# A change to a kernel

A Trainium2 kernel in raw Bass. Each change is traced through the code before it is run; then its result is given, and at the end why.

## The inputs

The reference program's inputs, by name, type and shape:

~~~text
x: float32 [1, 1024, 128]
ctx_1024: float32 [1, 6404, 128]
L0_attn_norm_w: float32 [128]
L0_attn_op_w: float32 [128, 128]
L0_attn_op_b: float32 [128]
L0_attn_f_in_w: float32 [514, 64]
L0_attn_f_conv_w: float32 [384, 4]
L0_attn_f_conv_b: float32 [384]
L0_attn_f_dt_bias: float32 [2]
L0_attn_f_A_log: float32 [2]
L0_attn_f_D: float32 [2]
L0_attn_f_gnorm_w: float32 [128]
L0_attn_f_outp_w: float32 [64, 128]
L0_attn_b_in_w: float32 [514, 64]
L0_attn_b_conv_w: float32 [384, 4]
L0_attn_b_conv_b: float32 [384]
L0_attn_b_dt_bias: float32 [2]
L0_attn_b_A_log: float32 [2]
L0_attn_b_D: float32 [2]
L0_attn_b_gnorm_w: float32 [128]
L0_attn_b_outp_w: float32 [64, 128]
L0_xattn_gamma_media: float32 [128]
L0_xattn_beta_media: float32 [128]
L0_xattn_gamma_lat: float32 [128]
L0_xattn_beta_lat: float32 [128]
L0_xattn_Wq: float32 [128, 1024]
L0_xattn_bq: float32 [1024]
L0_xattn_Wkv: float32 [128, 2048]
L0_xattn_bkv: float32 [2048]
L0_xattn_Wo: float32 [1024, 128]
L0_xattn_bo: float32 [128]
L0_ffn_ln_gamma: float32 [128]
L0_ffn_ln_beta: float32 [128]
L0_ffn_router_w: float32 [128, 8]
L0_ffn_gate_up_w: float32 [8, 128, 1024]
L0_ffn_down_w: float32 [8, 512, 128]
L0_ffn_shared_gate_up_w: float32 [128, 256]
L0_ffn_shared_down_w: float32 [128, 128]
~~~

## The kernel

This version passes the check below. Parts that the changes do not touch are left out, as marked.

~~~python
import numpy as np
from contextlib import ExitStack
import concourse.bass as bass
from concourse import mybir
F32, F16, U32 = mybir.dt.float32, mybir.dt.float16, mybir.dt.uint32
ACT, ALU, AX = mybir.ActivationFunctionType, mybir.AluOpType, mybir.AxisListType
P = 128
D = 128
T = 1024
TC = T // P
CTX = 6404
CC = CTX // P
LEFT = CTX - CC * P
HD = 64
H = 8
E, F, FS = 8, 512, 128
EPS = 1e-5
NCH = 1 + TC + CC
LAT0, CTX0 = 1, 1 + TC
QB = 512
NBLK = H * T // QB
ZS, AS, AHS = 16.0, 64.0, 16.0
SSC = ZS * AS
LIFT = 8 * float(np.log(2))
XS, WS, HS = 16.0, 64.0, 4.0
# ... lines 26 to 29 left out
TAIL = LOOP0 + 6 * LOOPN
KB = 15
KB_LEFT, KB_LAT = 12, 13
NU = KB * 4
UNITS_HEAD = [0, 2, 2, 2, 2, 2, 2]
# ... lines 35 to 41 stand in the diff
    def __init__(self, i, k):
        self.i, self.k = i, k
# ... lines 44 to 49 left out
def after(eng, s, n):
    if not (isinstance(n, int) and n == 0):
        eng.wait_ge(s, n)
def layer(nc, a, out):
    ctx = ExitStack()
    with ctx:
        def sb(name, shape, dt=F32):
            return ctx.enter_context(nc.sbuf_tensor(name, shape, dt))
        sems = {}
        def sem(name):
            sems[name] = ctx.enter_context(nc.semaphore(name))
            return sems[name]
        def carve(arena):
            at = [0]
            def take(shape, dt=F32, p=P):
                n = int(np.prod(shape))
                words = n if dt != F16 else (n + 1) // 2
                v = arena[0:p, at[0]:at[0] + words]
                at[0] += words
                assert at[0] <= arena.shape[1], (at[0], arena.shape)
                if dt != F32:
                    v = v.bitcast(dt)
                if len(shape) > 1:
                    names = "abcde"[:len(shape)]
                    v = v.rearrange(f"p ({' '.join(names)}) -> p {' '.join(names)}",
                                    **{k: s for k, s in zip(names, shape)})
                return v
            return take
        PS = ctx.enter_context(nc.psum_tensor("PS", [P, 8, 512], F32))
        z_arena = sb("z_arena", [P, 4 * NCH * P // 2])
        take = carve(z_arena)
# ... lines 81 to 93 stand in the diff
        take = carve(p_arena)
        Phi, Plo = take([3, 2 * QB], F16), take([3, 2 * QB], F16)
        P32 = take([2, 2 * QB])
        U_sb = take([2, QB])
        take = carve(p_arena)
# ... lines 99 to 102 left out
        take = carve(a_arena)
        take([4 * QB // 2])
        Wkv, Wo = take([2 * H * D]), take([H, D])
        take = carve(a_arena)
        A = take([4, 4, QB], F16)
        w_arena = sb("w_arena", [P, 15744])
        take = carve(w_arena)
        GUhi, GUlo = take([E, 2 * F], F16), take([E, 2 * F], F16)
        DNhi, DNlo = take([E, 4, D], F16), take([E, 4, D], F16)
        SGhi, SGlo = take([2 * FS], F16), take([2 * FS], F16)
        SDhi, SDlo = take([D], F16), take([D], F16)
        stage = take([2, 2 * F + 4 * D])
        take = carve(w_arena)
# ... lines 116 to 127 left out
        take = carve(ah_arena)
        AHhi, AHlo = take([H, 2, D], F16), take([H, 2, D], F16)
# ... lines 130 to 136 stand in the diff
        take = carve(m_arena)
# ... lines 138 to 143 stand in the diff
        Tm = sb("Tm", [P, 2, P])
        zer = sb("zer", [P, P])
# ... lines 146 to 150 left out
        st6 = sb("st6", [P, CC + 1, 6])
        mv = sb("mv", [P, CC + 1, 2])
        rs = sb("rs", [P, 4, CC + 1])
# ... lines 154 to 157 left out
        iota8 = sb("iota8", [P, E])
        rw = sb("rw", [P, E])
        rt = sb("rt", [P, 6, TC])
        V = {n: vecs[:, i:i + 1] for i, n in enumerate(
# ... lines 162 to 164 left out
        ld_x, ld_iw, ld_nd, ld_mw, ld_aw, ld_ctx, ld_fv = sem("ld_x"), sem("ld_iw"), sem("ld_nd"), sem("ld_mw"), sem("ld_aw"), [sem(f"ld_ctx{i}") for i in range(3)], sem("ld_fv")
        ld_st = [sem("ld_st0"), sem("ld_st1")]
        stage_used = sem("stage_used")
# ... lines 168 to 185 left out
        zt_lo_v = sem("zt_lo_v")
        bsel_ready, ld_b = sem("bsel_ready"), sem("ld_b")
        t_ready, wt_ps, wt_sb, ah_ps, ah_sb = sem("t_ready"), sem("wt_ps"), sem("wt_sb"), sem("ah_ps"), sem("ah_sb")
        ah_f32, ah_lo = sem("ah_f32"), sem("ah_lo")
        a_ps, a_hi, a_lo, r0_done = sem("a_ps"), sem("a_hi"), sem("a_lo"), sem("r0_done")
        mx_done, mx_read, m_col, m_neg, m_row = sem("mx_done"), sem("mx_read"), sem("m_col"), sem("m_neg"), sem("m_row")
        row_sum, row_hi, row_lo = sem("row_sum"), sem("row_hi"), sem("row_lo")
        qk_done, hi_ready, p32_ready, lo_ready = sem("qk_done"), sem("hi_ready"), sem("p32_ready"), sem("lo_ready")
# ... lines 194 to 203 stand in the diff
        def bcast_row(v, n):
            return v.rearrange("(o d) -> o d", o=1).to_broadcast([n, v.shape[0]])
        def col(v):
            return v.rearrange("(d o) -> d o", o=1)
        def loads(eng, s, pairs):
            for dst, src in pairs:
                eng.dma_start(dst, src).then_inc(s, 16)
# ... lines 211 to 213 left out
        for q, m in enumerate(dirs):
            lo, hi = HD * q, HD * q + HD
# ... lines 216 to 236 left out
        N_FV = 16 * len(fv)
        xr = a["x"][0].rearrange("(c p) d -> p c d", p=P)
        outr = out[0].rearrange("(c p) d -> p c d", p=P)
# ... lines 240 to 262 left out
        def _(sp):
# ... lines 264 to 278 left out
            for e in range(E + 1):
                if e >= 2:
                    sp.wait_ge(stage_used, NPART * (e - 1))
                b = stage[:, e % 2]
                if e < E:
                    sp.dma_start(b[:, 0:2 * F], a["gate_up_w"][e]).then_inc(ld_st[e % 2], 16)
                    sp.dma_start(b[:, 2 * F:].rearrange("p (i d) -> p i d", i=4),
                                 a["down_w"][e].rearrange("(i p) d -> p i d", p=P)).then_inc(ld_st[e % 2], 16)
                else:
                    sp.dma_start(b[:, 0:2 * FS], a["shared_gate_up_w"]).then_inc(ld_st[e % 2], 16)
# ... lines 289 to 295 stand in the diff
            g = nc.gpsimd
            n = [0]
            def settle(ins):
                n[0] += 1
                ins.then_inc(pool_step, 1)
                pool.wait_ge(pool_step, n[0])
# ... lines 302 to 361 left out
            for e in range(E + 1):
                pool.wait_ge(ld_st[e % 2], 32 * (e // 2) + 32)
                pairs = (GUhi[:, e], GUlo[:, e], DNhi[:, e], DNlo[:, e]) if e < E else (SGhi, SGlo, SDhi, SDlo)
                for k, (src, hi, lo) in enumerate(stage_parts(e % 2, pairs)):
                    n_piece = NPART * e + k + 1
                    g.tensor_scalar(src, src, WS, 0.0, ALU.mult, ALU.add).then_inc(w_scaled, 1)
                    pool.wait_ge(w_scaled, n_piece)
# ... lines 369 to 384 stand in the diff
            def root(k):
                act.wait_ge(sq_in, k)
                s.activation(rs[:, 1, :], rs[:, 0, :], ACT.Sqrt).then_inc(sq_out, 1)
            act.wait_ge(ld_x, 16)
            for c in range(TC):
                if c:
                    act.wait_ge(ss_x, c)
                s.activation(junk, x_sb[:, c, :], ACT.Square, accum_out=ssx[:, c:c + 1]).then_inc(ss_x, 1)
# ... lines 393 to 471 left out
            def weights(j, st):
# ... lines 473 to 478 left out
                s.activation(Phi[:, r % 3, 0:w], ps, ACT.Exp, scale=1 / SSC).then_inc(hi_ready, 1)
                if not early(j, st, 2):
                    act.wait_ge(lo_ready, g - 1)
                s.activation(P32[:, r % 2, 0:w], ps, ACT.Exp, scale=1 / SSC).then_inc(p32_ready, 1)
            def evac(j):
                act.wait_ge(pv_done, NS * j + NS)
# ... lines 485 to 493 stand in the diff
                    for k in range(6):
                        weights(j, Turn(i, k))
                for st in range(TAIL, NS):
# ... lines 497 to 502 stand in the diff
            a_high(1)
            s.activation(rt[:, 5, 0:1], iota8[:, 0:1], ACT.Exp)
            block_act(0, first=True)
# ... lines 506 to 551 stand in the diff
            n = [0]
            def settle(ins):
                n[0] += 1
                ins.then_inc(dve_step, 1)
                dve.wait_ge(dve_step, n[0])
            def inv_root(k, w, var, mul=1.0, add=EPS):
                v.tensor_scalar(rs[:, 0, 0:w], var, mul, add, ALU.mult, ALU.add).then_inc(sq_in, 1)
                dve.wait_ge(sq_in, k)
                dve.wait_ge(sq_out, k)
                settle(v.reciprocal(rs[:, 3, 0:w], rs[:, 1, 0:w]))
                settle(v.tensor_tensor(rs[:, 1, 0:w], rs[:, 3, 0:w], rs[:, 3, 0:w], ALU.mult))
                settle(v.tensor_tensor(rs[:, 1, 0:w], rs[:, 1, 0:w], rs[:, 0, 0:w], ALU.mult))
                settle(v.tensor_scalar(rs[:, 1, 0:w], rs[:, 1, 0:w], -0.5, 1.5, ALU.mult, ALU.add))
                settle(v.tensor_tensor(rs[:, 3, 0:w], rs[:, 3, 0:w], rs[:, 1, 0:w], ALU.mult))
# ... lines 566 to 704 left out
            def norm_stats(t, k):
                for c in range(TC):
                    last = v.bn_stats(st6[:, c, :], t[:, c, :])
                settle(last)
                for c in range(TC):
                    last = v.bn_aggr(mv[:, c, :], st6[:, c, :])
                settle(last)
                inv_root(k, TC, mv[:, 0:TC, 1])
            def norm_rows(dst, src):
                for c in range(TC):
                    last = v.tensor_scalar(dst[:, c, :], src[:, c, :], mv[:, c, 0:1], rs[:, 3, c:c + 1],
                                           ALU.subtract, ALU.mult)
                return last
# ... lines 718 to 750 left out
            def max_row(b):
# ... lines 752 to 756 left out
                pair = A[0:1, b % 4].rearrange("p (g k) n -> p g k n", g=2)
# ... lines 758 to 761 left out
            def low(j, st):
# ... lines 763 to 765 left out
                v.tensor_tensor(Plo[:, r % 3, 0:w], P32[:, r % 2, 0:w], Phi[:, r % 3, 0:w],
                                ALU.subtract).then_inc(lo_ready, 1)
            def project_acc(b, k):
                o = PS[:, 7 - k].rearrange("p (i n) -> p i n", n=256)
                dve.wait_ge(o_ps, 2 * b + k + 1)
                v.reciprocal(rden[:, 2 * k:2 * k + 2].unsqueeze(2), o[:, :, D:D + 1]).then_inc(o_rd, 1)
                dve.wait_ge(o_rd, 2 * b + k + 1)
                for i in range(2):
                    t = b // H * 4 + 2 * k + i
# ... lines 775 to 781 stand in the diff
                        for _ in range(UNITS_HEAD[st]):
# ... lines 783 to 788 stand in the diff
                        if maxes:
                            for _ in range(UNITS_TURN[k]):
                                unit_max(NU * b + 16 * i + (12 + u), u % 2, 4 * i + u // 4, u % 4)
                                u += 1
                        low(j, Turn(i, k))
                if maxes:
                    max_column(b)
                for st in range(TAIL, NS):
                    low(j, st)
                    if st == TAIL and maxes:
# ... lines 799 to 804 stand in the diff
            for pair in range(NU // 2):
                dve.wait_ge(mx_done, 2 * pair + 2)
# ... lines 807 to 814 left out
            block_dve(0, first=True)
# ... lines 816 to 860 stand in the diff
                    dve.wait_ge(f_silu, u + (1 - RING))
                lim = 10.0 * XS * WS
                v.tensor_scalar(gcl[:, k % RING], PS[:, k % 2], lim, -lim, ALU.min, ALU.max).then_inc(f_clip, 1)
            def hidden(u, k):
                dve.wait_ge(f_silu, u + 1)
                dve.wait_ge(f_up, u + 1)
                if not (isinstance(u, int) and u < RING):
                    dve.wait_ge(f_hi, u + (1 - RING))
# ... lines 869 to 911 stand in the diff
            def mm(o, l, r, start=True, stop=True):
                return t.matmul(o, l, r, start=start, stop=stop)
            pe.wait_ge(consts, 1)
            for c in range(TC):
                pe.wait_ge(xs_ready, c + 1)
                for q in range(2):
                    at = c if q == 0 else TC - 1 - c
# ... lines 919 to 1091 left out
            def unit_product(bank, kb, i, ring):
                static = isinstance(kb, int)
                latent = static and kb >= KB_LAT
                w = 2 * P if static and kb == KB_LEFT else QB
                at = LAT0 * P + (kb - KB_LAT) * QB if latent else kb * QB + CTX0 * P
# ... lines 1097 to 1106 left out
            def project(b, k):
                pe.wait_ge(u_evac, b + 1)
                for i in range(2):
                    for g in range(2):
                        at = (2 * k + i) * P
                        last = mm(PS[:, 7 - k, 256 * i:256 * i + D + 2], U_sb[:, g, at:at + P], VO[:, b % H, g, :],
                                  start=g == 0, stop=g == 1)
# ... lines 1114 to 1120 stand in the diff
                for st in range(LOOP0):
                    units = list(range(u, u + UNITS_HEAD[st])) if maxes else []
# ... lines 1123 to 1137 left out
                            pe.wait_ge(u_evac, j)
                        values_high(lagged, lag)
# ... lines 1140 to 1145 stand in the diff
                        units = list(range(u, u + UNITS_TURN[k])) if maxes else []
                        u += UNITS_TURN[k]
# ... lines 1148 to 1159 left out
                for st in range(TAIL, NS):
                    scores(j, st, ring, 0)
# ... lines 1162 to 1167 stand in the diff
                        if maxes:
# ... lines 1169 to 1209 left out
            block_pe(0, first=True)
# ... lines 1211 to 1278 stand in the diff
    "L0_xattn_beta_lat": "beta_lat", "L0_xattn_Wq": "Wq", "L0_xattn_bq": "bq", "L0_xattn_Wkv": "Wkv",
# ... lines 1280 to 1300 left out
~~~

## The check

Each version is built for the chip and then run in the instruction-level simulator with its race detector on. The run must end, and the outputs must be finite and agree with the reference within bounds. A version can fail by a data race, a semaphore race, a deadlock, NaN or inf, wrong values, a read of memory that it has not written, or a refusal by the build. The simulator fills memory that was never written with NaN and refuses most reads of bytes that still belong to an earlier tile. The race detector takes semaphore waits and drains, with what follows from them, as order. Queue order serves between TensorE's matmuls and transposes, except in the row-tile case below; on another engine it does not order a compute instruction's write after an earlier compute instruction's read, whatever the distance. It also counts as data races, when nothing orders them, two engines on one PSUM bank and 32-partition quadrant, reads included; two matmuls from different row tiles of one tiling mode into one bank and quadrant; and two Pool instructions in which different Q7 cores both read or both write the same 16 partitions, the cores being counted from each operand's start partition. A wait on an engine's compute instruction covers its earlier compute instructions. Most reads of SBUF or PSUM bytes last written under another tensor's name are refused, padding included.

## Change 1, to the kernel above

~~~diff
--- before.py
+++ after.py
@@ -35,7 +35,30 @@
 UNITS_TURN = [3, 3, 3, 3, 2, 2]
 RING = 4
 NPART = 6
-TILES = [([2], [3]), ([], []), ([], [4]), ([], [5]), ([6], [7]), ([], []), ([], [0]), ([], [1])]
+HT = TC // 2
+UNITS = 1 + 4 * E
+def unit_of(half, e, i):
+    return UNITS * half + 1 + 4 * e + i
+def tile_of(half, e, t):
+    if half:
+        return 42 + 4 * e + t
+    return 4 + 4 * e + t if isinstance(e, int) and e == 0 else 9 + t if isinstance(e, int) and e == 1 else 6 + 4 * e + t
+def shared_tile(half, t):
+    return 38 * half + t
+TURNED, ROUTED = 8, 13
+NTILES = tile_of(1, E - 1, HT - 1) + 1
+ALL_TILES = range(HT)
+def tiles_at(half, e, i):
+    plain = {0: ([("own", -2, 2)], [("own", -2, 3)]), 1: ([], []), 2: ([], [("own", -1, 0)]), 3: ([], [("own", -1, 1)])}
+    first = {(0, 0): {0: ([], []), 2: ([("shared", 0, 0)], [("shared", 0, 1)]), 3: ([("shared", 0, 2)], [("shared", 0, 3)])},
+             (0, 1): {0: ([], [])},
+             (0, 2): {1: ([], [("turned", 0, 0)])},
+             (0, 3): {1: ([], [("routed", 0, 0)])},
+             (1, 0): {0: ([], []), 1: ([], [("other", E - 1, 0)]), 2: ([], [("other", E - 1, 1)]),
+                      3: ([("other", E - 1, 2)], [("other", E - 1, 3)])},
+             (1, 1): {0: ([("shared", 0, 0)], [("shared", 0, 1)]), 1: ([("shared", 0, 2)], [("shared", 0, 3)])}}
+    return first.get((half, e) if isinstance(e, int) else None, {}).get(i, plain[i])
+BEFORE_SHARED = ([("other", E - 2, 2)], [("other", E - 2, 3)])
 def is_latent(chunk):
     return LAT0 <= chunk < CTX0
 class Turn:
@@ -81,13 +104,12 @@
         Zhi, Zlo = take([NCH, P], F16), take([NCH, P], F16)
         ZThi, ZTlo = take([NCH * P], F16), take([NCH * P], F16)
         take = carve(z_arena)
-        xfT = take([T])
-        xfhi, xflo = take([T], F16), take([T], F16)
+        xfT_1 = take([QB])
+        xfhi_1, xflo_1 = take([QB], F16), take([QB], F16)
         hhi, hlo = take([2, 4, QB], F16), take([2, 4, QB], F16)
+        shi, slo = take([QB], F16), take([QB], F16)
         gcl, sil, hid = take([RING, QB]), take([RING, QB]), take([RING, QB])
-        xf = take([TC, D])
-        lg, pr, cb, cb2 = (take([TC, E]) for _ in range(4))
-        mx8, ix8, ixf = take([TC, 8]), take([TC, 8], U32), take([TC, 8])
+        xf_1 = take([HT, D])
         p_arena = sb("p_arena", [P, CC * P])
         take = carve(p_arena)
         ctx_sb = take([CC, P])
@@ -130,7 +152,15 @@
         take = carve(ah_arena)
         xs2 = take([TC, 2, 2, HD])
         VO = sb("VO", [P, H, 2, D + 2])
-        WT = sb("WT", [P, 2, 5 * P])
+        wt_arena = sb("wt_arena", [P, 2 * 5 * P])
+        take = carve(wt_arena)
+        WT = take([2, 5 * P])
+        take = carve(wt_arena)
+        xfhi_0, xflo_0 = take([QB], F16), take([QB], F16)
+        lg, cb, cb2 = take([2, HT, E]), take([2, HT, E]), take([2, HT, E])
+        mx8, ix8, ixf = take([2, HT, 8]), take([2, HT, 8], U32), take([2, HT, 8])
+        ex, wts = take([2, HT]), take([2, 2, HT])
+        yi, ui = take([2 * HT], U32), take([2 * HT])
         AH32 = sb("AH32", [P, 2, D])
         acc = sb("acc", [P, TC, D])
         m_arena = sb("m_arena", [P, T])
@@ -138,6 +168,9 @@
         Bm, Xw, y1 = take([2, P]), take([2, P]), take([2, P])
         Ht = take([2, 2, HD])
         junk = y1[:, 0, :]
+        take = carve(m_arena)
+        xf_0, xfT_0 = take([HT, D]), take([QB])
+        xf, xfT, xfhi, xflo = (xf_0, xf_1), (xfT_0, xfT_1), (xfhi_0, xfhi_1), (xflo_0, xflo_1)
         R0 = sb("R0", [1, 2, QB])
         I32, J32, ones, Epat = (sb(n, [P, P]) for n in ("I32", "J32", "ones", "Epat"))
         I16 = sb("I16", [P, P], F16)
@@ -194,10 +227,10 @@
         pv_done, u_evac, o_ps, o_rd, o_acc = sem("pv_done"), sem("u_evac"), sem("o_ps"), sem("o_rd"), sem("o_acc")
         w_scaled, w_head = sem("w_scaled"), sem("w_head")
         xf_ready, xfT_ps, xfT_v, xf_hi, xf_lo = sem("xf_ready"), sem("xfT_ps"), sem("xfT_v"), sem("xf_hi"), sem("xf_lo")
-        rt_ps, rt_v, rt_a, comb_ready = sem("rt_ps"), sem("rt_v"), sem("rt_a"), sem("comb_ready")
+        rt_ps, rt_read, rt_v, rt_a = sem("rt_ps"), sem("rt_read"), sem("rt_v"), sem("rt_a")
         f_gate, f_up, f_clip, f_silu, f_hid, f_hi, f_lo = (sem(n) for n in ("f_gate", "f_up", "f_clip", "f_silu", "f_hid", "f_hi", "f_lo"))
         dn_ps, dn_acc = sem("dn_ps"), sem("dn_acc")
-        fin, stored = sem("fin"), sem("stored")
+        fin, stored, sq_st = sem("fin"), sem("stored"), sem("sq_st")
         block = ctx.enter_context(nc.Block())
         def xp_blocks(t, q):
             return t[:, q].rearrange("p (h n) -> p h n", h=2)[:, :, 0:HD]
@@ -289,7 +322,7 @@
                     sp.dma_start(b[:, 2 * FS:2 * FS + D], a["shared_down_w"]).then_inc(ld_st[e % 2], 16)
             for c in range(TC):
                 sp.wait_ge(fin, c + 1)
-                sp.dma_start(outr[:, c, :], xf[:, c, :]).then_inc(stored, 16)
+                sp.dma_start(outr[:, c, :], xf[c // HT][:, c % HT, :]).then_inc(stored, 16)
             sp.wait_ge(stored, 16 * TC)
         @block.gpsimd
         def _(pool):
@@ -369,16 +402,17 @@
                     g.tensor_copy(hi, src).then_inc(w_head, 1)
                     pool.wait_ge(w_head, n_piece)
                     g.tensor_tensor(lo, src, hi, ALU.subtract).then_inc(stage_used, 1)
-            def hidden_low(u, k, half, i):
+            def hidden_low(u, k, lo, hi):
                 pool.wait_ge(f_hi, u + 1)
-                g.tensor_tensor(hlo[:, half, i], hid[:, k % RING], hhi[:, half, i], ALU.subtract).then_inc(f_lo, 1)
-            for k in range(8):
-                hidden_low(k, k, k // 4, k % 4)
-            with pool.Fori(1, E) as e:
-                for k in range(8):
-                    hidden_low(8 * e + k, k, k // 4, k % 4)
+                g.tensor_tensor(lo, hid[:, k % RING], hi, ALU.subtract).then_inc(f_lo, 1)
+            def expert_low(half, e, par):
+                for i in range(4):
+                    hidden_low(unit_of(half, e, i), half + 1 + i, hlo[:, par, i], hhi[:, par, i])
             for half in range(2):
-                hidden_low(8 * E + half, half, half, 0)
+                hidden_low(UNITS * half, half, slo, shi)
+                with pool.Fori(0, E // 2) as pair:
+                    for par in range(2):
+                        expert_low(half, 2 * pair + par, par)
         @block.scalar
         def _(act):
             s = nc.scalar
@@ -485,9 +519,18 @@
                 if not (isinstance(j, int) and j == 0):
                     act.wait_ge(o_ps, 2 * j)
                 s.copy(U_sb, PS[:, 4:6, :]).then_inc(u_evac, 1)
-            def block_act(j, first=False, nxt=True):
+            def half_act(half, stage):
+                if stage == 0:
+                    act.wait_ge(xfT_v, half + 1)
+                    s.activation(xfhi[half], xfT[half], ACT.Copy, scale=XS).then_inc(xf_hi, 1)
+                else:
+                    act.wait_ge(rt_v, half + 1)
+                    s.activation(ex[:, half], ex[:, half], ACT.Exp).then_inc(rt_a, 1)
+            def block_act(j, first=False, nxt=True, end=False):
                 for st in range(LOOP0):
                     weights(j, st)
+                    if st == 6 and end:
+                        half_act(0, 0)
                     if st == 1 and not first:
                         evac(j - 1)
                 with act.Fori(0, LOOPN) as i:
@@ -497,6 +540,8 @@
                     weights(j, st)
                     if st == NS - 2 and nxt:
                         a_high(j + 2)
+                    if st == TAIL + 3 and end:
+                        half_act(0, 1)
             a_high(0)
             for h in range(EARLY, H):
                 head_act(h)
@@ -506,46 +551,54 @@
             with act.Fori(1, NBLK - 2) as j:
                 block_act(j)
             block_act(NBLK - 2, nxt=False)
-            block_act(NBLK - 1, nxt=False)
+            block_act(NBLK - 1, nxt=False, end=True)
             evac(NBLK - 1)
-            root(6)
-            root(7)
-            act.wait_ge(xfT_v, 2)
-            s.activation(xfhi, xfT, ACT.Copy, scale=XS).then_inc(xf_hi, 1)
-            act.wait_ge(rt_v, 1)
-            for c in range(TC):
-                s.activation(pr[:, c], lg[:, c], ACT.Exp, bias=rt[:, 0, c:c + 1],
-                             accum_out=rt[:, 1, c:c + 1]).then_inc(rt_a, 1)
             s.activation(rt[:, 5, 0:1], iota8[:, 0:1], ACT.Silu)
             def silu(u, k):
                 act.wait_ge(f_clip, u + 1)
                 if not (isinstance(u, int) and u < RING):
                     act.wait_ge(f_hid, u + (1 - RING))
                 s.activation(sil[:, k % RING], gcl[:, k % RING], ACT.Silu, scale=1 / (XS * WS)).then_inc(f_silu, 1)
-            def high(u, k, g2, i, first):
+            def high(u, k, dst, freed):
                 act.wait_ge(f_hid, u + 1)
-                if not first:
-                    act.wait_ge(dn_ps, 4 * g2 - 4)
-                s.copy(hhi[:, k // 4 % 2, i], hid[:, k % RING]).then_inc(f_hi, 1)
-            def expert_act(e, first=False):
-                for k in range(8):
-                    silu(8 * e + k, k)
-                    if not (first and k == 0):
-                        p = (k - 1) % 8
-                        high(8 * e + (k - 1), p, 2 * e + (-1 if k == 0 else p // 4), p % 4, first)
-            expert_act(0, first=True)
-            with act.Fori(1, E) as e:
-                expert_act(e, first=False)
-            silu(8 * E, 0)
-            high(8 * E - 1, 7, 2 * E - 1, 3, False)
-            silu(8 * E + 1, 1)
-            act.wait_ge(f_hid, 8 * E + 1)
-            act.wait_ge(dn_ps, 8 * E - 4)
-            s.copy(hhi[:, 0, 0], hid[:, 0]).then_inc(f_hi, 1)
-            act.wait_ge(f_hid, 8 * E + 2)
-            act.wait_ge(dn_ps, 8 * E)
-            s.copy(hhi[:, 1, 0], hid[:, 1]).then_inc(f_hi, 1)
-            root(8)
+                after(act, dn_ps, freed)
+                s.copy(dst, hid[:, k % RING]).then_inc(f_hi, 1)
+            def expert_high(half, e, par, i):
+                static = isinstance(e, int)
+                if static and e < 2:
+                    freed = tile_of(0, E - 2 + e, HT - 1) + 1 if half else 0
+                else:
+                    freed = tile_of(half, e - 2, HT - 1) + 1
+                high(unit_of(half, e, i), half + 1 + i, hhi[:, par, i], freed)
+            def shared_act(half):
+                silu(UNITS * half, half)
+                if half:
+                    expert_high(0, E - 1, 1, 3)
+            def expert_act(half, e, par):
+                for i in range(4):
+                    silu(unit_of(half, e, i), half + 1 + i)
+                    if i:
+                        expert_high(half, e, par, i - 1)
+                    elif isinstance(e, int) and e == 0:
+                        high(UNITS * half, half, shi, shared_tile(0, HT - 1) + 1 if half else 0)
+                    else:
+                        expert_high(half, e - 1, 1 - par, 3)
+                    if half == 0 and isinstance(e, int) and (e, i) == (2, 3):
+                        half_act(1, 0)
+                    if half == 0 and isinstance(e, int) and (e, i) == (5, 0):
+                        half_act(1, 1)
+                        s.activation(rt[:, 5, 0:1], iota8[:, 0:1], ACT.Silu)
+            shared_act(0)
+            for e in range(E):
+                expert_act(0, e, e % 2)
+            shared_act(1)
+            for e in range(4):
+                expert_act(1, e, e % 2)
+            with act.Fori(2, E // 2) as pair:
+                for par in range(2):
+                    expert_act(1, 2 * pair + par, par)
+            expert_high(1, E - 1, 1, 3)
+            root(6)
         @block.vector
         def _(dve):
             v = nc.vector
@@ -775,7 +828,105 @@
                     last = v.scalar_tensor_tensor(out=acc[:, t, :], in0=o[:, i, 0:D], scalar=rden[:, 2 * k + i:2 * k + i + 1],
                                                   in1=acc[:, t, :], op0=ALU.mult, op1=ALU.add)
                 last.then_inc(o_acc, 1)
-            def block_dve(j, first=False, maxes=True, nxt=True):
+            MAGIC = float(0x5F3759DF)
+            def half_norm(half, piece, twice=True):
+                w = 2 * HT if twice else HT
+                y = yi.bitcast(F32)[:, 0:w]
+                tiles = [HT * half + t for t in range(HT)]
+                if piece == 0:
+                    for t, c in enumerate(tiles):
+                        last = v.bn_stats(st6[:, t, :], acc[:, c, :])
+                    settle(last)
+                elif piece == 1:
+                    for t in range(HT):
+                        last = v.bn_aggr(mv[:, t, :], st6[:, t, :])
+                    settle(last)
+                    last = v.tensor_scalar(rs[:, 0, 0:HT], mv[:, 0:HT, 1], EPS, None, ALU.add)
+                    if twice:
+                        last = v.tensor_scalar(rs[:, 0, HT:w], mv[:, 0:HT, 1], 1.0 + EPS, EPS * EPS, ALU.mult, ALU.add)
+                    settle(last)
+                elif piece == 2:
+                    settle(v.tensor_scalar(yi[:, 0:w], rs[:, 0, 0:w].bitcast(U32), 1, None, ALU.logical_shift_right))
+                    v.tensor_scalar(ui[:, 0:w], rs[:, 0, 0:w], -0.5, None, ALU.mult)
+                    settle(v.tensor_scalar(yi[:, 0:w], yi[:, 0:w], -1.0, MAGIC, ALU.mult, ALU.add))
+                elif piece < 6:
+                    settle(v.tensor_tensor(rs[:, 1, 0:w], y, y, ALU.mult))
+                    settle(v.tensor_tensor(rs[:, 1, 0:w], rs[:, 1, 0:w], ui[:, 0:w], ALU.mult))
+                    dst = rs[:, 3, 0:w] if piece == 5 else y
+                    settle(v.scalar_tensor_tensor(out=dst, in0=rs[:, 1, 0:w], scalar=1.5, in1=y, op0=ALU.add, op1=ALU.mult))
+                elif piece < 8:
+                    for t in (0, 1) if piece == 6 else (2, 3):
+                        last = norm_row(xf[half][:, t, :], acc[:, tiles[t], :], t, HT if twice else 0)
+                        if not twice:
+                            last.then_inc(fin, 1)
+                    if twice:
+                        last.then_inc(xf_ready, 1)
+                else:
+                    for t in (0, 1) if piece == 8 else (2, 3):
+                        last = norm_row(acc[:, tiles[t], :], acc[:, tiles[t], :], t)
+                    settle(last)
+            def norm_row(dst, src, t, at=0):
+                return v.tensor_scalar(dst, src, mv[:, t, 0:1], rs[:, 3, at + t:at + t + 1], ALU.subtract, ALU.mult)
+            def turned(half, bank):
+                return v.tensor_scalar(xfT[half], PS[:, bank, :], V["g_f"], V["b_f"], ALU.mult, ALU.add)
+            def turned_low(half):
+                dve.wait_ge(xf_hi, half + 1)
+                v.scalar_tensor_tensor(out=xflo[half], in0=xfT[half], scalar=XS, in1=xfhi[half], op0=ALU.mult,
+                                       op1=ALU.subtract).then_inc(xf_lo, 1)
+            def route(half, piece):
+                m, l = mx8[:, half], lg[:, half]
+                wide = lambda x: x.unsqueeze(2).to_broadcast([P, HT, E])
+                if piece == 0:
+                    for t in range(HT):
+                        last = v.max(m[:, t], l[:, t])
+                    settle(last)
+                elif piece == 1:
+                    for t in range(HT):
+                        last = v.max_index(ix8[:, half, t], m[:, t], l[:, t])
+                    settle(last)
+                elif piece == 2:
+                    v.tensor_copy(ixf[:, half], ix8[:, half])
+                    v.tensor_tensor(ex[:, half].unsqueeze(2), m[:, :, 1:2], m[:, :, 0:1], ALU.subtract).then_inc(rt_v, 1)
+                elif piece == 3:
+                    dve.wait_ge(rt_a, half + 1)
+                    settle(v.tensor_scalar(wts[:, half, 0], ex[:, half], 1.0, HS * WS, ALU.add, ALU.mult))
+                    settle(v.reciprocal(wts[:, half, 0], wts[:, half, 0]))
+                    settle(v.tensor_tensor(wts[:, half, 1], wts[:, half, 0], ex[:, half], ALU.mult))
+                elif piece < 6:
+                    k, dst = piece - 4, (cb, cb2)[piece - 4][:, half]
+                    settle(v.tensor_tensor(dst, iota8[:].unsqueeze(1).to_broadcast([P, HT, E]),
+                                           ixf[:, half, :, k:k + 1].to_broadcast([P, HT, E]), ALU.is_equal))
+                    settle(v.tensor_tensor(dst, dst, wide(wts[:, half, k]), ALU.mult))
+                else:
+                    settle(v.tensor_tensor(cb[:, half], cb[:, half], cb2[:, half], ALU.add))
+            def half_in_block(st):
+                if st == 0:
+                    dve.wait_ge(o_acc, 2 * (NBLK // 2))
+                    half_norm(0, 0)
+                    half_norm(0, 1)
+                elif st in (1, 2, 3):
+                    half_norm(0, 2 * st)
+                    half_norm(0, 2 * st + 1)
+                elif st == 4:
+                    half_norm(0, 8)
+                    half_norm(0, 9)
+                elif st == 5:
+                    dve.wait_ge(ld_fv, N_FV)
+                    dve.wait_ge(xfT_ps, 1)
+                    turned(0, 6).then_inc(xfT_v, 1)
+                elif st == TAIL:
+                    turned_low(0)
+                    dve.wait_ge(rt_ps, 1)
+                    v.tensor_copy(lg[:, 0], PS[:, 7, 0:HT * E].rearrange("p (c e) -> p c e", c=HT)).then_inc(rt_read, 1)
+                    dve.wait_ge(rt_read, 1)
+                    route(0, 0)
+                elif st == TAIL + 1:
+                    route(0, 1)
+                    route(0, 2)
+                elif st == TAIL + 4:
+                    for piece in (3, 4, 5, 6):
+                        route(0, piece)
+            def block_dve(j, first=False, maxes=True, nxt=True, end=False):
                 b, u = j + 1, 0
                 for st in range(LOOP0):
                     if maxes:
@@ -783,6 +934,8 @@
                             unit_max(NU * b + u, u % 2, KB_LEFT + u // 4, u % 4)
                             u += 1
                     low(j, st)
+                    if end:
+                        half_in_block(st)
                 with dve.Fori(0, LOOPN) as i:
                     u = 0
                     for k in range(6):
@@ -799,6 +952,8 @@
                         max_row(b)
                     if st in (TAIL + 1, TAIL + 2) and not first:
                         project_acc(j - 1, st - TAIL - 1)
+                    if end:
+                        half_in_block(st)
                     if st == NS - 2 and nxt:
                         a_low(j + 2)
             a_low(0)
@@ -816,45 +971,9 @@
             with dve.Fori(1, NBLK - 2) as j:
                 block_dve(j)
             block_dve(NBLK - 2, nxt=False)
-            block_dve(NBLK - 1, maxes=False, nxt=False)
+            block_dve(NBLK - 1, maxes=False, nxt=False, end=True)
             project_acc(NBLK - 1, 0)
             project_acc(NBLK - 1, 1)
-            dve.wait_ge(o_acc, 2 * NBLK)
-            norm_stats(acc, 6)
-            settle(norm_rows(acc, acc))
-            norm_stats(acc, 7)
-            norm_rows(xf, acc).then_inc(xf_ready, 1)
-            dve.wait_ge(ld_fv, N_FV)
-            for i in range(2):
-                dve.wait_ge(xfT_ps, 4 * i + 4)
-                v.tensor_scalar(xfT[:, i * QB:(i + 1) * QB], PS[:, i, :], V["g_f"], V["b_f"], ALU.mult,
-                                ALU.add).then_inc(xfT_v, 1)
-            dve.wait_ge(xf_hi, 1)
-            v.scalar_tensor_tensor(out=xflo, in0=xfT, scalar=XS, in1=xfhi, op0=ALU.mult, op1=ALU.subtract).then_inc(xf_lo, 1)
-            dve.wait_ge(rt_ps, 1)
-            settle(v.tensor_copy(lg[:], PS[:, 2, 0:TC * E].rearrange("p (c e) -> p c e", c=TC)))
-            settle(v.tensor_reduce(rt[:, 0, :].unsqueeze(2), lg[:], AX.X, ALU.max))
-            v.tensor_scalar(rt[:, 0, :], rt[:, 0, :], -1.0, None, ALU.mult).then_inc(rt_v, 1)
-            dve.wait_ge(rt_a, TC)
-            settle(v.reciprocal(rt[:, 1, :], rt[:, 1, :]))
-            settle(v.tensor_tensor(pr[:], pr[:], rt[:, 1, :].unsqueeze(2).to_broadcast([P, TC, E]), ALU.mult))
-            for c in range(TC):
-                last = v.max(mx8[:, c], pr[:, c])
-            settle(last)
-            for c in range(TC):
-                last = v.max_index(ix8[:, c], mx8[:, c], pr[:, c])
-            settle(last)
-            settle(v.tensor_copy(ixf[:], ix8[:]))
-            settle(v.tensor_tensor(rt[:, 2, :].unsqueeze(2), mx8[:, :, 0:1], mx8[:, :, 1:2], ALU.add))
-            settle(v.reciprocal(rt[:, 2, :], rt[:, 2, :]))
-            settle(v.tensor_scalar(rt[:, 2, :], rt[:, 2, :], 1 / (HS * WS), None, ALU.mult))
-            settle(v.tensor_tensor(mx8[:, :, 0:2], mx8[:, :, 0:2],
-                                   rt[:, 2, :].unsqueeze(2).to_broadcast([P, TC, 2]), ALU.mult))
-            for k, dst in ((0, cb), (1, cb2)):
-                settle(v.tensor_tensor(dst[:], iota8[:].unsqueeze(1).to_broadcast([P, TC, E]),
-                                       ixf[:, :, k:k + 1].to_broadcast([P, TC, E]), ALU.is_equal))
-                settle(v.tensor_tensor(dst[:], dst[:], mx8[:, :, k:k + 1].to_broadcast([P, TC, E]), ALU.mult))
-            settle(v.tensor_tensor(cb[:], cb[:], cb2[:], ALU.add))
             def clip(u, k):
                 dve.wait_ge(f_gate, u + 1)
                 if not (isinstance(u, int) and u < RING):
@@ -869,43 +988,98 @@
                     dve.wait_ge(f_lo, u + (1 - RING))
                 v.scalar_tensor_tensor(out=hid[:, k % RING], in0=PS[:, 2 + k % RING], scalar=HS / (XS * WS),
                                        in1=sil[:, k % RING], op0=ALU.mult, op1=ALU.mult).then_inc(f_hid, 1)
-            def down_acc(e, half, t):
-                n, c = 8 * e + 4 * half + t, 4 * half + t
+            def down_acc(n, bank, c, share):
                 dve.wait_ge(dn_ps, n + 1)
                 if not (isinstance(n, int) and n < 2):
                     dve.wait_ge(dn_acc, n - 1)
-                share = 1 / (HS * WS) if isinstance(e, int) and e == E else cb[:, c, bass.ds(e, 1)]
-                v.scalar_tensor_tensor(out=acc[:, c, :], in0=PS[:, 6 + t % 2, 0:P], scalar=share,
+                v.scalar_tensor_tensor(out=acc[:, c, :], in0=PS[:, 6 + bank, 0:P], scalar=share,
                                        in1=acc[:, c, :], op0=ALU.mult, op1=ALU.add).then_inc(dn_acc, 1)
-            def expert_dve(e, first=False):
-                for k in range(8):
-                    clip(8 * e + k, k)
-                    if not (first and k < 1):
-                        hidden(8 * e + (k - 1), (k - 1) % 8)
-                    for m in sum(TILES[(k - 1) % 8], []):
-                        own = m < 2 and k > 0
-                        if own or not first:
-                            down_acc(e if own else e - 1, m // 4, m % 4)
-            expert_dve(0, first=True)
-            with dve.Fori(1, E) as e:
-                expert_dve(e)
-            clip(8 * E, 0)
-            hidden(8 * E - 1, 7)
-            for m in (1, 2):
-                down_acc(E - 1, 0, m)
-            clip(8 * E + 1, 1)
-            hidden(8 * E, 0)
-            down_acc(E - 1, 0, 3)
-            hidden(8 * E + 1, 1)
-            for m in range(4, 8):
-                down_acc(E - 1, m // 4, m % 4)
-            for m in range(8):
-                down_acc(E, m // 4, m % 4)
-            dve.wait_ge(dn_acc, TC * (E + 1))
-            norm_stats(acc, 8)
-            for c in range(TC):
-                v.tensor_scalar(xf[:, c, :], acc[:, c, :], mv[:, c, 0:1], rs[:, 3, c:c + 1],
-                                ALU.subtract, ALU.mult).then_inc(fin, 1)
+            def expert_acc(half, e, t):
+                share = cb[:, half, t, e:e + 1] if isinstance(e, int) else cb[:, half, t, bass.ds(e, 1)]
+                odd = (tile_of(half, e, t) if isinstance(e, int) else t) % 2
+                down_acc(tile_of(half, e, t), odd, HT * half + t, share)
+            def tile_dve(half, e, kind, k, t):
+                if kind == "own":
+                    expert_acc(half, e + k, t)
+                elif kind == "other":
+                    expert_acc(0, k, t)
+                elif kind == "shared":
+                    down_acc(shared_tile(half, t), t % 2, HT * half + t, 1 / (HS * WS))
+                elif kind == "turned":
+                    dve.wait_ge(dn_ps, TURNED + 1)
+                    turned(1, 6 + TURNED % 2).then_inc(xfT_v, 1)
+                    dve.wait_ge(xfT_v, 2)
+                    dve.wait_ge(dn_acc, TURNED)
+                    v.memset(ui[:, 0:1], 0.0).then_inc(dn_acc, 1)
+                else:
+                    dve.wait_ge(dn_ps, ROUTED + 1)
+                    v.tensor_copy(lg[:, 1], PS[:, 6 + ROUTED % 2, 0:HT * E].rearrange("p (c e) -> p c e", c=HT)).then_inc(rt_read, 1)
+                    dve.wait_ge(rt_read, 2)
+                    dve.wait_ge(dn_acc, ROUTED)
+                    v.memset(ui[:, 0:1], 0.0).then_inc(dn_acc, 1)
+            def side_work(half, e, i):
+                at = 4 * e + i
+                if half == 0:
+                    if at == 0:
+                        dve.wait_ge(o_acc, 2 * NBLK)
+                    if at < 8:
+                        half_norm(1, at)
+                    elif at == 12:
+                        turned_low(1)
+                    elif at in (13, 14):
+                        half_norm(1, at - 5)
+                    elif 15 <= at < 22 and at != 18:
+                        route(1, at - 15 if at < 18 else at - 16)
+                elif 5 <= at < 13:
+                    if at == 5:
+                        dve.wait_ge(dn_acc, shared_tile(1, 0))
+                    half_norm(0, at - 5, twice=False)
+            def shared_dve(half):
+                clip(UNITS * half, half)
+                if half:
+                    hidden(UNITS * half - 1, half + 3)
+                    for kind, k, t in sum(tiles_at(0, E - 1, 3), []):
+                        tile_dve(0, E - 1, kind, k, t)
+            def expert_dve(half, e, par):
+                static = isinstance(e, int)
+                for i in range(4):
+                    clip(unit_of(half, e, i), half + 1 + i)
+                    hidden(unit_of(half, e, i) - 1, half + i)
+                    if i:
+                        tiles, of = tiles_at(half, e, i - 1), (half, e)
+                    elif static and e == 0:
+                        tiles, of = BEFORE_SHARED if half else ([], []), (half, e)
+                    else:
+                        tiles, of = tiles_at(half, e - 1, 3), (half, e - 1)
+                    for kind, k, t in sum(tiles, []):
+                        tile_dve(*of, kind, k, t)
+                    if static:
+                        side_work(half, e, i)
+            shared_dve(0)
+            for e in range(E):
+                expert_dve(0, e, e % 2)
+            shared_dve(1)
+            for e in range(4):
+                expert_dve(1, e, e % 2)
+            with dve.Fori(2, E // 2) as pair:
+                for par in range(2):
+                    expert_dve(1, 2 * pair + par, par)
+            hidden(unit_of(1, E - 1, 3), 1 + 1 + 3)
+            for kind, k, t in sum(tiles_at(1, E - 1, 3), []):
+                tile_dve(1, E - 1, kind, k, t)
+            for t in (2, 3):
+                expert_acc(1, E - 2, t)
+            for t in ALL_TILES:
+                expert_acc(1, E - 1, t)
+                dve.wait_ge(dn_acc, tile_of(1, E - 1, t) + 1)
+                v.bn_stats(st6[:, t, :], acc[:, HT + t, :]).then_inc(sq_st, 1)
+            dve.wait_ge(sq_st, HT)
+            for t in ALL_TILES:
+                last = v.bn_aggr(mv[:, t, :], st6[:, t, :])
+            settle(last)
+            inv_root(6, HT, mv[:, 0:HT, 1])
+            for t in ALL_TILES:
+                norm_row(xf[1][:, t, :], acc[:, HT + t, :], t).then_inc(fin, 1)
         @block.tensor
         def _(pe):
             t = nc.tensor
@@ -1114,7 +1288,17 @@
                 last.then_inc(o_ps, 1)
             def slots(units):
                 return (units[0:1], units[1:2], units[2:3]) if len(units) == 3 else (units[0:1], [], units[1:2])
-            def block_pe(j, first=False, maxes=True, nxt=True):
+            def half_turned(half, bank):
+                pe.wait_ge(xf_ready, 2 * half + 2)
+                for t_ in range(HT):
+                    last = t.transpose(PS[:, bank, t_ * P:(t_ + 1) * P], xf[half][:, t_, :], I32[:])
+                return last
+            def half_routed(half, bank):
+                pe.wait_ge(xfT_v, half + 1)
+                for t_ in range(HT):
+                    last = mm(PS[:, bank, t_ * E:(t_ + 1) * E], xfT[half][:, t_ * P:(t_ + 1) * P], rw[:])
+                return last
+            def block_pe(j, first=False, maxes=True, nxt=True, end=False):
                 b = j + 1
                 ring, nring = j % 4, (j + 1) % 4
                 u = 0
@@ -1140,6 +1324,11 @@
                     some(s2)
                     if lagged is not None:
                         values_low(lagged, lag)
+                    if end and st == 4:
+                        pe.wait_ge(o_acc, 2 * (NBLK - 2))
+                        half_turned(0, 6).then_inc(xfT_ps, 1)
+                    if end and st == 6:
+                        half_routed(0, 7).then_inc(rt_ps, 1)
                 with pe.Fori(0, LOOPN) as i:
                     u = 0
                     for k in range(6):
@@ -1162,6 +1351,8 @@
                     scores(j, st, ring, 1)
                     if st == TAIL + 1 and maxes:
                         max_to_row(b)
+                    if st == TAIL + 2 and end:
+                        pe.wait_ge(rt_read, 1)
                     if st == TAIL + 2 and not first:
                         project(j - 1, 0)
                     if st == TAIL + 3:
@@ -1211,68 +1402,85 @@
             with pe.Fori(1, NBLK - 2) as j:
                 block_pe(j)
             block_pe(NBLK - 2, nxt=False)
-            block_pe(NBLK - 1, maxes=False, nxt=False)
+            block_pe(NBLK - 1, maxes=False, nxt=False, end=True)
             for r in (NS - 2, NS - 1):
                 values_high(NS * (NBLK - 1) + r, r)
                 values_low(NS * (NBLK - 1) + r, r)
             pe.wait_ge(o_acc, 2 * (NBLK - 1))
             project(NBLK - 1, 0)
             project(NBLK - 1, 1)
-            pe.wait_ge(xf_ready, 1)
-            for c in range(TC):
-                t.transpose(PS[:, c // 4, c % 4 * P:(c % 4 + 1) * P], xf[:, c, :], I32[:]).then_inc(xfT_ps, 1)
-            pe.wait_ge(xfT_v, 2)
-            for c in range(TC):
-                last = mm(PS[:, 2, c * E:(c + 1) * E], xfT[:, c * P:(c + 1) * P], rw[:])
-            last.then_inc(rt_ps, 1)
             pe.wait_ge(xf_hi, 1)
             pe.wait_ge(xf_lo, 1)
-            pe.wait_ge(rt_v, 1)
             def gate_up(u, k, hi, lo, at, o, half):
                 if o == 0 and not (isinstance(u, int) and u < 2):
                     pe.wait_ge(f_clip, u - 1)
                 if o == 1 and not (isinstance(u, int) and u < RING):
                     pe.wait_ge(f_hid, u + (1 - RING))
-                xh, xl = (x[:, half * QB:(half + 1) * QB] for x in (xfhi, xflo))
+                xh, xl = xfhi[half], xflo[half]
                 bank, c = PS[:, 2 + k % RING if o else k % 2], slice(at, at + P)
                 mm(bank, hi[:, c], xh, stop=False)
                 mm(bank, hi[:, c], xl, start=False, stop=False)
                 mm(bank, lo[:, c], xh, start=False).then_inc((f_gate, f_up)[o], 1)
-            def down(n, n_low, half, c, his, los):
-                pe.wait_ge(f_lo, n_low)
+            def down(n, odd, ready, hid_hi, hid_lo, his, los):
+                pe.wait_ge(f_lo, ready)
                 if not (isinstance(n, int) and n < 2):
                     pe.wait_ge(dn_acc, n - 1)
-                o = PS[:, 6 + c % 2, 0:P]
+                o = PS[:, 6 + odd, 0:P]
                 for i in range(len(his)):
-                    hh, hl = (h[:, half, i, c * P:(c + 1) * P] for h in (hhi, hlo))
-                    mm(o, hh, his[i], start=i == 0, stop=False)
-                    mm(o, hh, los[i], start=False, stop=False)
-                    last = mm(o, hl, his[i], start=False, stop=i == len(his) - 1)
+                    mm(o, hid_hi[i], his[i], start=i == 0, stop=False)
+                    mm(o, hid_hi[i], los[i], start=False, stop=False)
+                    last = mm(o, hid_lo[i], his[i], start=False, stop=i == len(his) - 1)
                 last.then_inc(dn_ps, 1)
-            def routed_down(e, m):
-                down(8 * e + m, 8 * e + (4 * (m // 4) + 4), m // 4, m % 4,
+            def expert_down(half, e, par, t):
+                at = slice(t * P, (t + 1) * P)
+                n = tile_of(half, e, t)
+                down(n, (n if isinstance(e, int) else t) % 2, unit_of(half, e, 3) + 1,
+                     [hhi[:, par, i, at] for i in range(4)], [hlo[:, par, i, at] for i in range(4)],
                      [DNhi[:, e, i, :] for i in range(4)], [DNlo[:, e, i, :] for i in range(4)])
-            def expert_pe(e, first=False):
-                pe.wait_ge(stage_used, NPART * e + NPART)
-                for k in range(8):
+            def tile_pe(half, e, par, kind, k, t):
+                if kind == "own":
+                    expert_down(half, e + k, (par + k) % 2, t)
+                elif kind == "other":
+                    expert_down(0, k, k % 2, t)
+                elif kind == "shared":
+                    at = slice(t * P, (t + 1) * P)
+                    down(shared_tile(half, t), t % 2, UNITS * half + 1, [shi[:, at]], [slo[:, at]], [SDhi], [SDlo])
+                elif kind == "turned":
+                    pe.wait_ge(dn_acc, TURNED - 1)
+                    half_turned(1, 6 + TURNED % 2).then_inc(dn_ps, 1)
+                else:
+                    pe.wait_ge(dn_acc, ROUTED - 1)
+                    half_routed(1, 6 + ROUTED % 2).then_inc(dn_ps, 1)
+            def shared_pe(half):
+                if half:
+                    pe.wait_ge(xf_hi, 2)
+                    pe.wait_ge(xf_lo, 2)
+                else:
+                    pe.wait_ge(stage_used, NPART * E + 2)
+                for o in range(2):
+                    gate_up(UNITS * half, half, SGhi, SGlo, FS * o, o, half)
+                    if half:
+                        for kind, k, t_ in BEFORE_SHARED[o]:
+                            tile_pe(0, E, 0, kind, k, t_)
+            def expert_pe(half, e, par):
+                for i in range(4):
                     for o in range(2):
-                        gate_up(8 * e + k, k, GUhi[:, e], GUlo[:, e], k % 4 * P + F * o, o, k // 4)
-                        for m in TILES[k][o]:
-                            if m < 2 or not first:
-                                routed_down(e if m < 2 else e - 1, m)
-            expert_pe(0, first=True)
-            with pe.Fori(1, E) as e:
-                expert_pe(e)
-            pe.wait_ge(stage_used, NPART * E + 2)
-            for half in range(2):
-                for o in range(2):
-                    gate_up(8 * E + half, half, SGhi, SGlo, FS * o, o, half)
-                    if half == 0:
-                        routed_down(E - 1, 2 + o)
-            for m in range(4, 8):
-                routed_down(E - 1, m)
-            for m in range(8):
-                down(8 * E + m, 8 * E + m // 4 + 1, m // 4, m % 4, [SDhi], [SDlo])
+                        gate_up(unit_of(half, e, i), half + 1 + i, GUhi[:, e], GUlo[:, e], i * P + F * o, o, half)
+                        for kind, k, t_ in tiles_at(half, e, i)[o]:
+                            tile_pe(half, e, par, kind, k, t_)
+            shared_pe(0)
+            for e in range(E):
+                expert_pe(0, e, e % 2)
+            shared_pe(1)
+            for e in range(4):
+                expert_pe(1, e, e % 2)
+            with pe.Fori(2, E // 2) as pair:
+                for par in range(2):
+                    expert_pe(1, 2 * pair + par, par)
+            for t_ in (2, 3):
+                expert_down(1, E - 2, 0, t_)
+            for t_ in range(HT):
+                expert_down(1, E - 1, 1, t_)
 _NAMES = {
     "x": "x", "ctx_1024": "ctx", "L0_attn_norm_w": "norm_w", "L0_attn_op_w": "op_w", "L0_attn_op_b": "op_b",
     "L0_xattn_gamma_media": "gamma_media", "L0_xattn_beta_media": "beta_media", "L0_xattn_gamma_lat": "gamma_lat",
~~~

### Trace

1. The hunks, in order.
- `TILES` becomes `HT = 4`, `UNITS = 33`, `unit_of`, `tile_of`, `shared_tile`, `tiles_at`, `BEFORE_SHARED`.
- z_arena loses full-width `xfT`, `xfhi`, `xflo`, `xf` and router tiles; gains `xfT_1`, `xfhi_1`, `xflo_1`, `shi`, `slo`, `xf_1`.
- `WT` becomes a view of `wt_arena` (1280 words), shared with `xfhi_0`, `xflo_0`, `lg`, `cb`, `cb2`, `mx8`, `ix8`, `ixf`, `ex`, `wts`, `yi`, `ui`.
- m_arena (1024 words) gains `xf_0`, `xfT_0`.
- Semaphores `rt_read`, `sq_st` arrive; `comb_ready` leaves.
- SP stores from `xf[c // HT]`; Pool, ACT, DVE and PE are reorganised by half, with half 0's norm, turn and routing inside the last attention block.

2. Space. In `wt_arena`: 256 + 256, three of 64, three of 64, `ex` 8, `wts` 16, `yi` 8, `ui` 8, total 936 of 1280. In m_arena: 512 + 512 = 1024 exactly. z_arena has 4·59·64 = 15104 words (CC = 50, NCH = 59). The take is 512 + 256 + 256 + 2048 + 2048 + 256 + 256 + 3·2048 + 512 = 12288. All fit.

3. Tile numbers. Half 0: shared 0–3, expert 0 gives 4–7, 8 is the turn, expert 1 gives 9–12, 13 is routing, expert 2 gives 14–17, expert 7 gives 34–37. Shared half 1: 38–41, half 1 experts 42 + 4e + t, last 73. Does PE issue in this order? Half 0, e=0: i=2 shared 0, 1; i=3 shared 2, 3. e=1: i=0 none, i=2 own −1 tile 0 (n=4), i=3 n=5. e=2: i=0 n=6, 7; i=1 `turned` (8); i=2 n=9; i=3 n=10. e=3: i=0 n=11, 12; i=1 `routed` (13); i=2 n=14; i=3 n=15. e=4, i=0: 16, 17. e=7: i=0 gives e=5 t=2, 3 (28, 29), i=2, 3 gives 30, 31. `BEFORE_SHARED` gives 32, 33; half 1 e=0 i=1: 34, i=2: 35, i=3: 36, 37. e=1: i=0 and i=1 give shared 38–41, then i=2, 3 give 42, 43. e=2 i=0: 44, 45. The order agrees through the tail 68–73.

4. Bank parity. For symbolic e, half 1: 42 + 4e + t has parity t. Static code uses n % 2. Shared uses t % 2, and 38 + t has parity t. Tiles 9 + t have parity 1 − t, static. Turn 8 takes bank 6, route 13 bank 7. Each `down` with n ≥ 2 waits `dn_acc >= n - 1`, so tile n−2 has been read. Closed.

5. DVE order. `expert_dve` takes the tiles of slot i−1 after `hidden` of the preceding unit. For half 1 e=0 i=0 it takes `BEFORE_SHARED` after hidden of unit 33 (shared); `shared_dve(1)` handles `tiles_at(0,7,3)`, which is n=31. Then e=0 i=1 has slot 0, empty. Consistent. Does PE block meanwhile? Within `shared_pe(1)`, tiles 32 and 33 need `dn_acc` 31 and 32. DVE gives 32 (n=31's accumulation) after hidden(32), before clip(34). PE has issued both gate_ups of unit 32 before, so no cycle.

6. The rings. `unit_of(0,0,0)` = 1, k = half + 1 + i = 1. For e=1: u=5, k=1; u mod 4 = 1. Half 1: u = 33 + 1 + 4e + i, mod 4 = 2 + i = k mod 4; shared 33 has k=1. gate bank k % 2: unit 33 odd, k=1. `hidden(unit-1, half+i)` matches. Pool uses the same indices, in units 0, 1–32, 33, 34–65; hidden(32): u=32, k=4, slot 0. Good.

7. ACT `high` order: shi for u=0 after silu(1), then unit 1. Half 1: silu(33), high(32), silu(34), high(33) into shi, and so on. The `freed` waits: hhi par 0 for e=2 needs tile_of(0,0,3)+1 = 8. Does ACT's wait close with PE? PE at e=2 emits tiles 6, 7 in slot 0, before needing f_lo of e=2. ACT's high for e=2 i=0 follows silu(2, i=1), which needs PE's gate (2,1), after tiles 6, 7. Good. Half 1 e=0 i=0: freed is tile_of(0,6,3)+1 = 34, i.e. tile 33, issued in `shared_pe`. e=1: freed 38, tile 37 issued in e=0 slot 3; high is after silu(1,1). The static shi wait in half 1: tile 3 done. Fori from 2 uses tile_of(1,e−2,3)+1. Good.

8. f_lo readiness. Tile n waits `f_lo >= unit_of(half,e,3)+1`: expert 0 units 1–4, value 5, 0-based unit 4. hlo overwrite by Pool follows f_hi, hence the dn_ps wait. Does hlo's new write wait on the tile reading hlo? Yes, through ACT's wait before f_hi. Tile 0–3 ready: unit 0, value 1. Shared half 1: 34. Good. PE issuing 32 needs f_lo for expert 7's... no: n=32 is expert 6, t=2, units 25–28, value 29. n=34, expert 7, needs f_lo 33: high(32) happens in `shared_act(1)`. PE is at half 1 e=0 slot 1, having issued unit 33, 34 and 35's up. Good.

9. Half 0 inside the last block: `WT` bytes and m_arena. `half_norm(0,0)` writes st6, mv, rs, then `yi` over WT. WT belongs to the early weight transformation (`wt_ps`, `wt_sb`); its readers on PE precede the attention blocks. "Most reads of SBUF or PSUM bytes last written under another tensor's name are refused" concerns tensors; both views carry `wt_arena`, and every new view is written first. The order of WT's last PE read before DVE's writes follows from DVE's `o_ps` waits in `project_acc`. The left-out middle users cannot be examined.

10. Rows. `dve.wait_ge(o_acc, 2 * (NBLK // 2))` = 16: NBLK = 16, so that is blocks 0–7, t = b // 8·4 + 2k + i, half 0's rows. All printed rows of half 0 are final. In block 15, `project_acc(14)` touches half 1's rows. `half_norm(0, 2·1..)` runs pieces 2–7, then 8 and 9. Piece 2 computes the `yi` shift, whose next line waits for it through settle; `ui` is issued before the settled instruction, so covered. Piece 5 writes rs[3]. Pieces 6 and 7 write xf_0 and each increments xf_ready: 2. Pieces 8, 9 overwrite acc in place after xf reads: does queue order fail for write-after-read? Piece 8 writes acc tiles 0, 1, read by piece 6 with no explicit wait: st 3 does pieces 6, 7; st 4 does pieces 8, 9 after `low(j, 4)`, which waits in left-out lines.  

11. Is the acc write ordered after the read, then? Stage 3 ends with `half_norm(0, 6)` and `half_norm(0, 7)`: piece 6 reads acc tiles 0, 1 through `norm_row(xf[half][:, t, :], acc[:, tiles[t], :], ...)`, and `last.then_inc(xf_ready, 1)` is an increment, not a wait. Stage 4 runs `low(j, 4)`, then piece 8 writes `norm_row(acc[:, tiles[t], :], acc[:, tiles[t], :], t)`, tiles 0, 1. DVE never waits on `xf_ready`. The remaining candidate is `low(j, 4)`. It consumes P32 of stage 4, for which ACT waits `lo_ready, g - 1`, a count reaching only `low(j, 2)`, earlier on DVE than piece 6. Its left-out waits could concern Plo's three-slot ring, i.e. the values of stage 1, also earlier. PE waits `xf_ready` 2 only in `half_turned`, after the scores of stage 4; DVE first waits on its result (`xfT_ps`) at stage 5. So no printed chain orders piece 6's reads before piece 8's writes. Pieces 7 and 9 differ: piece 8's `settle(last)` covers both earlier reads.

12. Does half 1 share this? Pieces 6, 7 run at `at` 6, 7 and 8, 9 at 13, 14. Between them DVE waits `dn_ps >= 9`, posted by PE after `xf_ready` 4. Ordered. Half 0's final pass writes xf, not acc.

13. Routing and PSUM. Bank 6 at stage 4: PE waits `o_acc` 28, so block 13's readers are done; DVE's `turned` reads it, and PE's wait on `xfT_v` precedes `project`. Bank 7 is guarded by `rt_read`. The weights 1/((1+ex)·HS·WS) equal the old renormalised top-two softmax. The combined root uses var(1+EPS)+EPS², the two norms in one. Values agree.

14. Weighing: semaphore counts, tiles and rings close, and values look right. The exposed place is acc tiles 0 and 1 in the last block, a DVE write after a DVE read with queue order alone; the check does not take that as order at any distance, and no wait printed covers it. The left-out waits of `low` could matter, but their ring distances point earlier. The forecast is a data race there.

Verdict before the run: it fails with a data race (chance of passing: 27 in 100).

### Result

The version deadlocked.

~~~text
DeadlockException: Deadlock detected!
simulate(): machine quiescent with 44 timeline(s) still parked — deadlock:
  core 0 I-128: parked on SemWait { wait: SyncWait { sync_type: semaphore, id: 234, ant_name: Some("fin"), wait_mode: sem_ge_imm, wait_value: Some(1), wait_reg: None }, receive_overhead_ns: 0 }
  core 0 I-1573: parked on SemWait { wait: SyncWait { sync_type: semaphore, id: 227, ant_name: Some("f_clip"), wait_mode: sem_ge_imm, wait_value: Some(22), wait_reg: None }, receive_overhead_ns: 4 }
  core 0 I-3865: parked on SemWait { wait: SyncWait { sync_type: semaphore, id: 224, ant_name: Some("rt_a"), wait_mode: sem_ge_imm, wait_value: Some(2), wait_reg: None }, receive_overhead_ns: 7 }
  core 0 I-571: parked on SemWait { wait: SyncWait { sync_type: semaphore, id: 230, ant_name: Some("f_hi"), wait_mode: sem_ge_reg, wait_value: None, wait_reg: Some("Pool_tmp_568") }, receive_overhead_ns: 35 }
  core 0 I-8686: parked on SemWait { wait: SyncWait { sync_type: semaphore, id: 233, ant_name: Some("dn_acc"), wait_mode: sem_ge_imm, wait_value: Some(20), wait_reg: None }, receive_overhead_ns: 29 }
[cut]
~~~

## Trying a fix

The cut message parks ACT on `f_clip` 22, DVE on `rt_a` 2 and PE on `dn_acc` 20. DVE reaches `route(1, 3)` at `at` 19, before `clip(21)`, which alone makes `f_clip` 22. ACT runs `half_act(1, 1)` only at (5, 0), behind `silu(21)`, so it never posts that `rt_a`. PE's tile 21 waits for tile 19, which DVE takes later. The exponential must precede `silu(21)`; `rt_v` 2 comes at `at` 17, so ACT can run it at (4, 2), leaving DVE's placement alone. The same side-work line ends at 21, piece 5: piece 6, adding `cb2` to `cb`, never runs for half 1, so the bound becomes 23. Step 11's unordered overwrite of half 0's `acc` tiles also gets a wait on `xf_ready`.

~~~diff
--- before.py
+++ after.py
@@ -586,5 +586,5 @@
                     if half == 0 and isinstance(e, int) and (e, i) == (2, 3):
                         half_act(1, 0)
-                    if half == 0 and isinstance(e, int) and (e, i) == (5, 0):
+                    if half == 0 and isinstance(e, int) and (e, i) == (4, 2):
                         half_act(1, 1)
                         s.activation(rt[:, 5, 0:1], iota8[:, 0:1], ACT.Silu)
@@ -863,4 +863,5 @@
                         last.then_inc(xf_ready, 1)
                 else:
+                    dve.wait_ge(xf_ready, 2 * half + 2)
                     for t in (0, 1) if piece == 8 else (2, 3):
                         last = norm_row(acc[:, tiles[t], :], acc[:, tiles[t], :], t)
@@ -1029,5 +1030,5 @@
                     elif at in (13, 14):
                         half_norm(1, at - 5)
-                    elif 15 <= at < 22 and at != 18:
+                    elif 15 <= at < 23 and at != 18:
                         route(1, at - 15 if at < 18 else at - 16)
                 elif 5 <= at < 13:
~~~

At (4, 2) ACT needs `clip(19)`, `hidden(18)` and `rt_v` 2, all issued by DVE before it waits for `rt_a` 2, so the cycle opens. Piece 6 finishes at `at` 22, well before tile 42 reads `cb`. The added wait asks for 2 or 4 increments that DVE has already issued, so it cannot block. Half 1 has not yet been run to its end, and a race or wrong value there is the remaining risk. Chance of passing: 77 in 100.

The patched version passed the check.

The run confirms that the patched version passes; it was not run on a chip. The `(4, 2)` move cures the cycle and 23 restores the missing piece. The `xf_ready` wait may add more order than needed: "unordered overwrite" guesses at `low`'s left-out waits. In half 1 it adds nothing needed: the wait for `dn_ps` 9 that step 12 names already stands between those reads and writes. The change's overlap stays. Moving DVE's pieces 3 to 6 to `at` 20 to 23 would also open the cycle (not run).

## Why change 1 failed

A wait may not stand ahead of an instruction on its own queue that the signalling engine needs before its increment; the rule comes from the order of each queue in the code. Before the change all routing, both its waits and its increments, stood ahead of the first `clip` on DVE and the first `silu` on ACT, so no unit of the expert pipeline lay between them.

The second fault is one of range: a Python range that hands out pieces has to reach the last one. Without `route(1, 6)` half 1's `cb` would hold only the first expert's weights, which gives wrong values and no wait to miss.

A chip would hang as well on the cycle, since the Trainium skill's page "Debugging Trainium Hangs" lists an unsatisfiable set of semaphore waits among the causes of hangs.

The trace in hindsight. No step ran `rt_v` and `rt_a` for half 1. Step 7 followed ACT's `high` but passed over `(e, i) == (5, 0)`. Step 12 stopped at pieces 6 to 9. Step 14's claim that the semaphore counts close is therefore false for `rt_a`; the tiles and rings it names with them do close. Both slots stood in printed lines.

Step 13's "Values agree" is also false: the sum `cb + cb2` was skipped for half 1. Step 9 is loose on one call: `half_norm(0, 0)` writes only `st6`; piece 1 writes `mv` and `rs`, and piece 2 writes `yi`.

Steps 10, 11 and 14 forecast a race on acc tiles 0 and 1. The run ended in a deadlock instead, and the patched version has a wait there, so its pass does not show whether those lines raced without it. The waits inside `low` are left out. Step 11 argued from ring distances about lines it could not see, and a verdict could not rest on that.

To carry over. When side work with a cross-engine handshake is slotted into a software pipeline by slot number, set both engines' slots side by side and check that the signalling engine reaches its increment without needing an instruction that stands behind the waiting engine's wait. Also run the slot range to its last value, to see that every piece is called.
